# A change to a kernel

A Trainium2 kernel in raw Bass. Each change is traced through the code before it is run; then its result is given, and at the end why.

## The inputs

From the reference program:

~~~python
kernel_name = 'mk_seq_preln_d4_jaxref_r8_07a5ff'
~~~

The reference program's inputs, by name, type and shape:

~~~text
L0_attn_x: float32 [16, 256, 128]
L0_attn_Wqkv: float32 [384, 128]
L0_attn_Wproj: float32 [128, 128]
L0_attn_bproj: float32 [128]
L0_ffn_w_gate: int32 [384, 128]
L0_ffn_w_up: int32 [384, 128]
L0_ffn_w_down: int32 [128, 384]
L1_attn_Wqkv: float32 [128, 384]
L1_attn_bqkv: float32 [384]
L1_attn_Wout: float32 [128, 128]
L1_attn_bout: float32 [128]
L1_ffn_router_w: float32 [16, 128]
L1_ffn_correction_bias: float32 [16]
L1_ffn_gate_w: float32 [16, 128, 32]
L1_ffn_up_w: float32 [16, 128, 32]
L1_ffn_down_w: float32 [16, 32, 128]
L1_ffn_shared_gate_w: float32 [256, 128]
L1_ffn_shared_up_w: float32 [256, 128]
L1_ffn_shared_down_w: float32 [128, 256]
L2_attn_in_proj_w: float32 [128, 128]
L2_attn_conv_w: float32 [128, 1, 4]
L2_attn_conv_b: float32 [128]
L2_attn_W_q: float32 [128, 128]
L2_attn_W_k: float32 [128, 128]
L2_attn_W_v: float32 [128, 128]
L2_attn_W_alpha: float32 [128, 128]
L2_attn_b_alpha: float32 [128]
L2_attn_W_beta: float32 [128, 128]
L2_attn_b_beta: float32 [128]
L2_attn_out_proj_w: float32 [128, 128]
L2_ffn_W1: float32 [512, 128]
L2_ffn_b1: float32 [512]
L2_ffn_W2: float32 [128, 512]
L2_ffn_b2: float32 [128]
L3_attn_Wr: float32 [128, 2]
L3_attn_br: float32 [2]
L3_attn_step_bias: float32 [3]
L3_attn_ln1_g: float32 [128]
L3_attn_ln1_b: float32 [128]
L3_attn_ln2_g: float32 [128]
L3_attn_ln2_b: float32 [128]
L3_attn_ls1: float32 [128]
L3_attn_ls2: float32 [128]
L3_attn_Wqkv: float32 [128, 384]
L3_attn_Wout: float32 [128, 128]
L3_attn_Wgate: float32 [128, 128]
L3_attn_Win_ssm: float32 [128, 256]
L3_attn_conv_w: float32 [128, 1, 4]
L3_attn_conv_b: float32 [128]
L3_attn_Wout_ssm: float32 [128, 128]
L3_attn_Wg: float32 [128, 8]
L3_attn_W1: float32 [8, 128, 256]
L3_attn_W2: float32 [8, 256, 128]
L3_attn_W3: float32 [8, 128, 256]
L3_ffn_router_kernel_DE: float32 [128, 8]
L3_ffn_kernel_gating_EDF: float32 [8, 128, 256]
L3_ffn_kernel_up_EDF: float32 [8, 128, 256]
L3_ffn_kernel_down_EFD: float32 [8, 256, 128]
~~~

## The kernel

This version passes the check below. Parts that the changes do not touch are left out, as marked.

~~~python
from contextlib import ExitStack
import numpy as np
import concourse.bass as bass
from concourse import mybir
F32 = mybir.dt.float32
F32R = mybir.dt.float32r
BF16 = mybir.dt.bfloat16
I32 = mybir.dt.int32
ALU = mybir.AluOpType
ACT = mybir.ActivationFunctionType
AX = mybir.AxisListType
P = 128
BATCH, T, C = 16, 256, 128
TILES = BATCH * T // P
BLK = 512
NBLK = BATCH * T // BLK
H, HD = 16, 8
# ... lines 18 to 39 left out
        self.sem, self.per, self.base = sem, per, base
    def at(self, it, k=None):
# ... lines 42 to 53 left out
class Kernel:
# ... lines 55 to 59 left out
        self.ps = ctx.enter_context(nc.psum_tensor("ps", [P, 8, 512], F32))
# ... lines 61 to 65 left out
        self.scr2 = self.sb("scr2", [P, 9728])
# ... lines 67 to 80 left out
        self.neghalf = self.sb("neghalf", [P, 64])
# ... lines 82 to 87 left out
        self.combine = self.sb("combine", [P, TILES, 16])
        self.small = self.sb("small", [P, 512])
# ... lines 90 to 93 left out
    def sb(self, name, shape, dt=F32):
        return self.ctx.enter_context(self.nc.sbuf_tensor(name, shape, dt))
    def sem(self, name):
        self.nsem += 1
        return self.ctx.enter_context(self.nc.semaphore(name))
    def signals(self, blocks, **per):
        found = {}
        for name, n in per.items():
            if name not in self.events:
                self.events[name] = [self.sem(name), 1 if name in PRIMED else 0]
            sem, base = self.events[name]
            found[name] = Signal(sem, n, base)
            self.events[name][1] = base + n * blocks
        return found
# ... lines 108 to 114 left out
    def carve(self, *shapes, base=None):
        out, at = [], 0
        base = self.scr if base is None else base
        for s in shapes:
            n = int(np.prod(s))
            v = base[:, at:at + n]
            if len(s) == 2:
                v = v.rearrange("p (a b) -> p a b", b=s[1])
            elif len(s) == 3:
                v = v.rearrange("p (a b c) -> p a b c", b=s[1], c=s[2])
            elif len(s) == 4:
                v = v.rearrange("p (a b c d) -> p a b c d", b=s[1], c=s[2], d=s[3])
            out.append(v)
            at += n
        assert at <= base.shape[1], (at, base.shape)
        return out
# ... lines 131 to 144 left out
class Norm:
    def __init__(self, k, tiles, bank, router=None, tail_t=None, scale=None, shift=None, src=None):
        self.k, self.J, self.bank, self.router, self.tail_t = k, tiles, bank, router, tail_t
        self.scale, self.shift, self.src = scale, shift, src
# ... lines 149 to 167 left out
            dve.wait_ge(self.e["turned"].sem, self.e["turned"].at(it - 1))
# ... lines 169 to 198 left out
        ins.then_inc(self.e["turned"].sem, 1)
# ... lines 200 to 209 left out
    def act(self, act, it):
        k = self.k
        act.wait_ge(self.e["turned"].sem, self.e["turned"].at(it))
        src = k.ps[:, self.bank, 0:self.J * P]
# ... lines 214 to 221 left out
        if self.scale is None:
            act.activation(dst, src, ACT.Copy).then_inc(self.e["xt_ready"].sem, 1)
        else:
            act.activation(dst, src, ACT.Identity, bias=self.shift, scale=self.scale).then_inc(self.e["xt_ready"].sem, 1)
# ... lines 226 to 264 left out
def phase_linear_attention(k):
    nc, ps, w, cst = k.nc, k.ps, k.w["l0"], k.w["const"]
# ... lines 267 to 269 left out
    xs, qneg, kneg, phq, phk, vb, bd, ksb, rden, oT, tmp = k.carve(
        (512,), (512,), (4, 128), (512,), (4, 128), (4, 129), (2, 128), (2, 128), (512,), (512,), (4, 128),
        base=k.scr2)
# ... lines 273 to 285 left out
    def pe(pe):
# ... lines 287 to 306 left out
        def late(it, stage):
            if stage == 0:
# ... lines 309 to 314 left out
                ins.then_inc(e["out_ready"].sem, 1)
# ... lines 316 to 325 left out
    def act(act):
        def body(it, late):
            for n, t in enumerate((qneg, kneg)):
                act.wait_ge(e["neg_ready"].sem, e["neg_ready"].at(it, n + 1))
                act.activation(t, t, ACT.Exp).then_inc(e["exp_ready"].sem, 1)
# ... lines 331 to 334 left out
            act.activation(vb[:, :, 0:128].rearrange("p (b t) c -> p b t c", b=2), kpart(128),
                           ACT.Copy).then_inc(e["v_ready"].sem, 1)
            late()
        over_late(act, NBLK, body, lambda it: ln.act(act, it))
    def dve(dve):
        dve.wait_ge(k.arrive["l0"], 16)
        def body(it, late):
# ... lines 342 to 347 left out
            if begun(it):
                dve.wait_ge(e["out_ready"].sem, e["out_ready"].at(it - 1))
# ... lines 350 to 362 left out
        def late(it, stage):
            if stage == 0:
                dve.wait_ge(e["out_ready"].sem, e["out_ready"].at(it))
# ... lines 366 to 371 left out
                dve.tensor_tensor(oT, ps[:, 4, :], rden, ALU.mult).then_inc(e["norm_ready"].sem, 1)
            if stage == 1:
# ... lines 374 to 378 left out
                xb = k.X[:, bass.ts(it, 4), :]
# ... lines 380 to 386 left out
def phase_ffn(k, w, chunks, per_y, func=ACT.Silu, b1=None, comb_t=None, routed=0, comb=None, finish=None, ln=None,
              pre=None, store=None, consts=None):
    nc, ps = k.nc, k.ps
# ... lines 390 to 396 left out
    read, normed, turned, routes = (1, 4, 6, 8) if outs > 1 else (-1, 1, 2, 4)
# ... lines 398 to 548 left out
def tiles4(ap):
    return ap.rearrange("p (j c) -> p j c", c=P)
def row4(ap, n=4):
    return ap.rearrange("p (a c) -> p a c", a=1).broadcast_to([P, n, ap.shape[1]])
# ... lines 553 to 569 left out
def spread_last(ap, m):
    return ap.rearrange("p (n a) -> p n a", a=1).broadcast_to([P, ap.shape[1], m])
def phase_route_groups(k, comb_t):
    nc, ps, cst, w = k.nc, k.ps, k.w["const"], k.w["l1f"]
# ... lines 574 to 577 left out
    def act(act):
        act.wait_ge(e["bounded"].sem, e["bounded"].at(0))
        act.activation(expn, expn, ACT.Exp, scale=-1.0).then_inc(e["score_exp"].sem, 1)
        def body(it):
            act.wait_ge(t["comb_turned"].sem, t["comb_turned"].at(it))
            act.activation(comb_t[0:16, bass.ts(it, BLK)], ps[0:16, 0, :], ACT.Copy).then_inc(t["comb_kept"].sem, 1)
# ... lines 584 to 594 left out
    def pool(pool):
        pool.wait_ge(e["combined"].sem, e["combined"].at(0))
        def body(it):
# ... lines 598 to 600 left out
            pool.tensor_copy(stage, k.combine[:, bass.ts(it, 4), :]).then_inc(t["staged"].sem, 1)
# ... lines 602 to 645 left out
def phase_route_two(k, renormalise):
    cst = k.w["const"]
# ... lines 648 to 652 left out
    def act(act):
        act.wait_ge(e["shifted"].sem, e["shifted"].at(0))
        act.activation(v, v, ACT.Exp).then_inc(e["prob_exp"].sem, 1)
        if soft:
            act.wait_ge(s["gap_ready"].sem, s["gap_ready"].at(0))
            act.activation(pair[:, 0, :], pair[:, 0, :], ACT.Exp).then_inc(s["gap_exp"].sem, 1)
    def dve(dve):
        dve.tensor_reduce(top[:, 0:TILES], k.logits[:, :, 0:8], AX.X, ALU.max)
        dve.drain()
        dve.tensor_tensor(v, k.logits[:, :, 0:8], spread_last(top[:, 0:TILES], 8),
                          ALU.subtract).then_inc(e["shifted"].sem, 1)
# ... lines 664 to 675 left out
        if soft:
            dve.tensor_reduce(pair[:, 1, :], v, AX.X, ALU.max)
            dve.drain()
            dve.tensor_tensor(pair[:, 0, :], pair[:, 1, :], pair[:, 0, :], ALU.subtract).then_inc(s["gap_ready"].sem, 1)
# ... lines 680 to 716 left out
        (2, 4, 256), (2, 4, 256), (2, 4, 256), (2, 256), (2, 2, 4, 32), (2, 2, 128), base=k.scr_r))
class AttentionConstants:
# ... lines 719 to 721 left out
    def sp(self, sp):
# ... lines 723 to 725 left out
        if self.biased:
            for n, src in enumerate(("bq", "bk")):
                for r in range(4):
                    for g in range(4):
                        at = 64 * (g // 2) + 16 * r + g % 2
                        sp.dma_start(bqk[at:at + 15:2, n:n + 1], w[src][32 * g:32 * g + 8, r:r + 1]).then_inc(
# ... lines 732 to 745 left out
        for n, src in enumerate(("wq", "wk")):
# ... lines 747 to 785 left out
    for it in range(n):
# ... lines 787 to 789 left out
def phase_attention(k, name, w, biased, causal, finish, ln):
    nc, ps, cst = k.nc, k.ps, k.w["const"]
# ... lines 792 to 795 left out
    PT, on, oT, tmp = k.carve((2, 4, 512), (2, 128), (256,), (2, 128), base=k.scr)
# ... lines 797 to 808 left out
    def sp(sp):
        for c in range(BATCH):
            for half in range(2):
# ... lines 812 to 816 left out
                for n, dst, parts in ((0, qa, (0, 0, 1, 1)), (1, ka, (2, 3, 2, 3))):
                    for slot in range(4):
                        sp.dma_start(dst[slot:P:4, c % 2, 2 * half:2 * half + 2, :].bitcast(F32),
                                     split[64 * half:64 * half + 64, c % 2, parts[slot], :].bitcast(F32)).then_inc(sig.sem, 16)
    def pool(pool):
        def combined(c, half):
# ... lines 823 to 833 left out
            pool.tensor_tensor(comb[:, half, :, :, 8:16], four, comb[:, half, :, :, 0:8].bitcast(F32),
                               ALU.subtract).then_inc(e["comb_ready"].sem, 1)
# ... lines 836 to 843 left out
    def pe(pe):
# ... lines 845 to 876 left out
        def scores(c, p, turn):
# ... lines 878 to 894 left out
            if turn == 4 and causal:
                for a in range(2):
                    pe.matmul(ps[:, 2 * x + a, 0:P], i100, mnat[:, 0:P], start=False, stop=True, skip_group_check=True)
                    ins = pe.matmul(ps[:, 2 * x + a, 384:512], i100, mnat[:, 384:512], start=False, stop=True,
                                    skip_group_check=True)
                ins.then_inc(e["nat_ready"].sem, 1)
        def values(c, g, kt):
            if kt == 0:
                pe.wait_ge(e["prob_ready"].sem, e["prob_ready"].at(c, 2 * g + 2))
                if g == 0:
                    pe.wait_ge(e["v_kept"].sem, e["v_kept"].at(c))
                    if has(c - 1):
                        pe.wait_ge(e["o_kept"].sem, e["o_kept"].at(c - 1))
# ... lines 908 to 914 left out
        def turn_values(c):
            pe.wait_ge(e["o_kept"].sem, e["o_kept"].at(c))
# ... lines 917 to 922 left out
            ins.then_inc(e["o_turned"].sem, 1)
# ... lines 924 to 1011 left out
    def act(act):
        def exponentials(b, s):
# ... lines 1014 to 1019 left out
            act.activation(PT[:, g % 2, 2 * x:2 * x + 2, :], ps[:, 4:6, :],
                           ACT.Exp).then_inc(e["prob_ready"].sem, 1)
# ... lines 1022 to 1029 left out
        def keep_maxima(c, half):
# ... lines 1031 to 1037 left out
            act.activation(mt[:, half, :], ps[:, 7, 0:256], ACT.Copy).then_inc(e["mt_kept"].sem, 1)
# ... lines 1039 to 1046 left out
        def keep_sums(c):
            act.wait_ge(e["pv_done"].sem, e["pv_done"].at(c))
            if has(c - 1):
                act.wait_ge(e["o_turned"].sem, e["o_turned"].at(c - 1))
            act.activation(ob, ps[:, 6, :], ACT.Copy).then_inc(e["o_kept"].sem, 1)
# ... lines 1052 to 1060 left out
        def keep_logits(c):
            act.wait_ge(ln.e["logits_ready"].sem, ln.e["logits_ready"].at(c))
            n = ln.router.shape[1]
            act.activation(k.logits[:, 2 * c:2 * c + 2, 0:n], ps[:, 7, 256:256 + 2 * n].rearrange("p (j n) -> p j n", n=n),
                           ACT.Copy).then_inc(ln.e["logits_read"].sem, 1)
# ... lines 1066 to 1085 left out
    def dve(dve):
# ... lines 1087 to 1099 left out
        def low(c):
            if has(c - 2):
                dve.wait_ge(here(c, 0).sem, here(c, 0).at(c // 2 - 1))
                dve.wait_ge(here(c, 1).sem, here(c, 1).at(c // 2 - 1))
            dve.wait_ge(e["qk_high"].sem, e["qk_high"].at(c))
            for n in range(2):
                dve.scalar_tensor_tensor(split[:, c % 2, 2 * n + 1, :], ps[:, 7, n * 256:n * 256 + 256], bqk[:, n:n + 1],
                                         split[:, c % 2, 2 * n, :].bitcast(F32), ALU.add,
                                         ALU.subtract).then_inc(e["qk_split"].sem, 1)
        def normalised(c):
            dve.wait_ge(e["o_turned"].sem, e["o_turned"].at(c))
            if has(c - 1):
                dve.wait_ge(e["heads_turned"].sem, e["heads_turned"].at(c - 1))
            turned = ps[:, 7, :].rearrange("p (n a u d) -> p n a u d", a=8, u=2, d=HD)
# ... lines 1114 to 1140 left out
    dve.drain()
def two(ap):
    return ap.rearrange("p (s t) -> p s t", s=2)
def phase_delta_inputs(k, qkv, alpha, beta):
    nc, ps, w = k.nc, k.ps, k.w["l2a"]
# ... lines 1146 to 1152 stand in the diff
            if begun(it):
                pe.wait_ge(e["conv_ready"].sem, e["conv_ready"].at(it - 1))
            pe.matmul(ps[:, 0, :], w["win"], k.XT[:, bass.ts(it, BLK)], start=True,
                      stop=True).then_inc(e["xp_ready"].sem, 1)
            late()
# ... lines 1158 to 1167 left out
    def act(act):
# ... lines 1169 to 1171 left out
            late()
        def late(it):
            act.wait_ge(e["five_ready"].sem, e["five_ready"].at(it))
            act.activation(sq, ps[:, 1:5, 0:256], ACT.Square).then_inc(e["squares"].sem, 1)
            act.wait_ge(e["gates_ready"].sem, e["gates_ready"].at(it))
# ... lines 1177 to 1186 stand in the diff
        def body(it, late):
            dve.wait_ge(e["xp_ready"].sem, e["xp_ready"].at(it))
            conv_taps(dve, two(c), two(ps[:, 0, :]), w["cw"], w["cb"])
            dve.drain().then_inc(e["conv_ready"].sem, 1)
            late()
# ... lines 1192 to 1194 left out
        def late(it):
            dve.wait_ge(e["five_ready"].sem, e["five_ready"].at(it))
            dve.tensor_tensor(gz[:, 1], tiles4(ps[:, 5, :]), row4(w["bb"]), ALU.add)
            dve.wait_ge(e["squares"].sem, e["squares"].at(it))
            dve.tensor_tensor(gz[:, 0], ps[:, 1:5, 384:512], row4(w["ba"]), ALU.add).then_inc(e["gates_ready"].sem, 1)
            dve.tensor_reduce(n2.rearrange("p a b -> p (a b)"), sq.rearrange("p a (b d) -> p (a b) d", d=64), AX.X, ALU.add)
            dve.drain()
            dve.tensor_scalar(n2, n2, 1e-24, None, ALU.max).then_inc(e["norms_ready"].sem, 1)
            dve.wait_ge(e["gates_kept"].sem, e["gates_kept"].at(it))
            dve.tensor_reduce(ab, gz.rearrange("p a j (h d) -> p (a j h) d", d=64), AX.X, ALU.add)
            dve.drain()
            dve.tensor_scalar(alpha[:, bass.ts(it, 4), :], ab[:, 0:8].rearrange("p (j h) -> p j h", h=2), 1.0 / 64, None,
# ... lines 1207 to 1223 stand in the diff
    k.add_phase(pe=pe, act=act, pool=pool, dve=dve)
def phase_decays(k, alpha, la, gam):
    ps, cst = k.ps, k.w["const"]
    e = k.signals(1, clamped=1, logs=1, log_sums=1)
    def dve(dve):
        dve.tensor_scalar(alpha, alpha, 1e-19, None, ALU.max).then_inc(e["clamped"].sem, 1)
    def act(act):
        act.wait_ge(e["clamped"].sem, e["clamped"].at(0))
        act.activation(la, alpha, ACT.Ln).then_inc(e["logs"].sem, 1)
        act.wait_ge(e["log_sums"].sem, e["log_sums"].at(0))
        act.activation(gam, ps[:, 0, 0:128].rearrange("p (a b) -> p a b", a=2), ACT.Exp)
    def pe(pe):
        pe.wait_ge(e["logs"].sem, e["logs"].at(0))
        flat = la.rearrange("p t h -> p (t h)")
        pe.matmul(ps[:, 0, 0:64], cst["upinc"], flat, start=True, stop=True)
        pe.matmul(ps[:, 0, 64:128], cst["gt"], flat, start=True, stop=True).then_inc(e["log_sums"].sem, 1)
    k.add_phase(dve=dve, act=act, pe=pe)
# ... lines 1241 to 1258 stand in the diff
        return 2 * t + h
    def hs(h):
# ... lines 1261 to 1268 stand in the diff
        return slice(4 * it, 4 * it + 4)
    def chunk(ap, c):
# ... lines 1271 to 1347 stand in the diff
            for n in range(4):
                for a in range(2):
                    small(block(2 * hf + 1, n, a), Y0[parts[a], 4 * hf + n, :], eye[parts[a], :], n == 0, (64 * a, 64 * a))
            for n in range(4):
                for a in range(2):
                    ins = small(block(2 * hf + 1, 4 + n, a), eye[parts[a], :], Y0[parts[a], 4 * hf + n, :], False,
                                (64 * a, 64 * a))
            ins.then_inc(e["xy_ready"].sem, 1)
        def apply_low(it, l, hf):
            wait(pe, "xy_kept", it, 2 * (l - 1) + hf + 1)
            if l == 1:
# ... lines 1359 to 1365 stand in the diff
            wait(pe, "lx_masked", it, 2 * (l - 1) + hf + 1)
            for n in range(4):
                for a in range(2 if l < LV - 1 else 1):
                    y = Y0[parts[a], 4 * hf + n, :] if l == 1 else XY[parts[a], hf, 1, n, :]
                    small(block(2 * hf + 1, n, a), y, T1[parts[a], 4 * hf + n, :], False, (64 * a, 64 * a))
            for n in range(4):
                for a in range(2):
                    y = Y0[parts[a], 4 * hf + n, :] if l == 1 else XY[parts[a], hf, 1, n, :]
                    ins = small(block(2 * hf + 1, 4 + n, a), T1[parts[a], 4 * hf + n, :], y, False, (64 * a, 64 * a))
            ins.then_inc(e["xy_ready"].sem, 1)
# ... lines 1376 to 1382 stand in the diff
            wait(pe, "below_kept", it, hf + 1)
            for n in range(4):
                un = 4 * hf + n
                ins = small(block(2 * hf, n, 0), T1[parts[1], un, :], XTm[parts[1], un, 64:128], True, (64, 0), True)
            ins.then_inc(e["corner_ready"].sem, 1)
        def first_values(v):
            wait(pe, "corner_kept", v)
            wait(pe, "out_read", v - 1)
# ... lines 1391 to 1395 left out
        def state(v):
            wait(pe, "u0_kept", v)
            wait(pe, "wkt_ready", v)
            if there(v - 2):
                pe.wait_ge(ln.e["xt_ready"].sem, ln.e["xt_ready"].at(v - 2))
            for b in range(2):
                ins = pe.matmul(ps[:, 7, b * P:(b + 1) * P], wkt[:, b, :], U[:, 2 * b, :], start=True, stop=True)
# ... lines 1403 to 1435 stand in the diff
                ins = pe.matmul(ps[:, 6, t * P:(t + 1) * P], oT[:, t * P:(t + 1) * P], w["wout"], start=True, stop=True)
            ins.then_inc(e["out_ready"].sem, 1)
        def gap(it, n):
            a, v, z = it + 1, it - 1, it - 2
            if there(v):
                if n == 1:
                    first_values(v)
                if n == 2:
                    state(v)
                if n == 3:
# ... lines 1446 to 1466 stand in the diff
            for hf in range(2):
                if there(it - 1):
                    apply_below(it - 1, hf)
                if there(it):
                    deposit(it, hf)
            for hf in range(2):
                if there(it - 1):
# ... lines 1474 to 1482 left out
        for it in range(-1, NBLK + 2):
            window(it)
    def act(act):
        def four(bank, n, rows):
            return ps[rows, bank, 256 * n:256 * n + 256].rearrange("p (n c) -> p n c", c=64)
        def keep_xy(it, l, hf):
            wait(act, "xy_ready", it, 2 * l + hf + 1)
# ... lines 1490 to 1493 left out
            else:
                if hf == 0:
                    wait(act, "u1_ready", it - 1)
                act.activation(XY[parts[0], hf, 0], four(2 * hf + 1, 0, parts[0]), ACT.Copy)
                for a in range(2):
                    ins = act.activation(XTm[parts[a], units(hf), 64 * a:64 * a + 64], four(2 * hf + 1, 1, parts[a]), ACT.Copy)
            ins.then_inc(e["xy_kept"].sem, 1)
        def keep_corner(it, hf):
# ... lines 1502 to 1528 stand in the diff
                ln.act(act, z)
# ... lines 1530 to 1544 stand in the diff
                    keep_xy(it, 0, hf)
            for hf in range(2):
                if there(it - 1):
                    keep_corner(it - 1, hf)
            gap(it, 0)
            for l in range(1, LV):
                for hf in range(2):
                    gap(it, 2 * l - 1 + hf)
                    if there(it):
                        keep_xy(it, l, hf)
        for it in range(-1, NBLK + 3):
            window(it)
    def dve(dve):
# ... lines 1558 to 1561 left out
            dve.tensor_copy(eye[parts[a], :], cst["ident"][parts[a], c])
# ... lines 1563 to 1569 left out
        def mask_level(it, l, hf):
            wait(dve, "lx_ready", it, 2 * (l - 1) + hf + 1)
            if l > 1:
                wait(dve, "xy_ready", it, 2 * (l - 1) + hf + 1)
            else:
                wait(dve, "corner_ready", it - 1, hf + 1)
            dve.tensor_tensor(T1[:, units(hf), :], raw(hf), row4(levels[:, l - 1, :]),
                              ALU.mult).then_inc(e["lx_masked"].sem, 1)
        def keep_below(it, hf):
# ... lines 1579 to 1665 stand in the diff
                        mask_level(it, l, hf)
                    gap(it, 2 * l - 1 + hf)
        for it in range(-1, NBLK + 2):
            window(it)
    k.add_phase(pe=pe, act=act, dve=dve, pool=pool)
def phase_ternary(k, names):
    ps, cst, w = k.ps, k.w["const"], k.w["l2f"]
    e = k.signals(len(names), abs_rows=1, abs_sum=1)
# ... lines 1674 to 1702 left out
def phase_mix_inputs(k, xp, ssm, gate, wsum, rest):
    nc, ps, w, cst = k.nc, k.ps, k.w["l3a"], k.w["const"]
# ... lines 1705 to 1735 left out
    def act(act):
        def body(it):
# ... lines 1738 to 1742 left out
            act.activation(gg, tiles4(ps[:, 2, :]), ACT.Sigmoid).then_inc(e["g_gate"].sem, 1)
# ... lines 1744 to 1792 left out
def eight_layers(nc, dram):
    with ExitStack() as ctx:
        k = Kernel(nc, ctx, dram)
        region = lambda at, n: k.region[:, at:at + n * TILES].rearrange("p (t c) -> p t c", t=TILES)
        X = k.X
        phase_setup(k)
        phase_linear_attention(k)
        def add_y(bias=None):
            def finish(dve, it, acc, tmp, e):
                y = tiles4(k.ps[:, 4, :])
                xb = X[:, bass.ts(it, 4), :]
# ... lines 1804 to 1814 left out
        def add_attention(dve, it, y, tmp, e):
            dve.tensor_tensor(tmp, y, row4(k.w["l1a"]["bout"], 2), ALU.add).then_inc(e["proj_read"].sem, 1)
            dve.drain()
            xb = X[:, bass.ts(it, 2), :]
# ... lines 1819 to 1827 left out
        qkv = region(0, 384)
        heads = lambda at: k.small[:, at:at + 64].rearrange("p (t h) -> p t h", h=2)
        alpha, beta, la = heads(0), heads(64), heads(128)
        gam = k.small[:, 192:320].rearrange("p (a b) -> p a b", a=2)
# ... lines 1832 to 1844 left out
        def blend(dve, it, y, tmp, e):
            tl = bass.ts(it, 2)
            dve.tensor_tensor(tmp, y, gate[:, tl, :], ALU.mult).then_inc(e["proj_read"].sem, 1)
# ... lines 1848 to 1854 left out
        phase_attention(k, "l3a", w, False, False, blend,
                        Norm(k, 2, 7, router=w["wg"], tail_t=tail_t, scale=w["g2"], shift=w["be2"],
                             src=lambda t: xp[:, t, :]))
# ... lines 1858 to 1879 left out
        def last(dve, it, acc, tmp, e):
            xb = X[:, bass.ts(it, 4), :]
# ... lines 1882 to 1892 left out
        block = ctx.enter_context(nc.Block())
# ... lines 1894 to 1908 left out
def phase_twice_normed(k, xp, consts):
    first = k.signals(NBLK, var1_ready=1, rstd1_ready=1)
    w = k.w["l3a"]
    ln = Norm(k, 4, 7, scale=w["g1"], shift=w["be1"], src=lambda t: xp[:, t, :])
    def dve(dve):
        def body(it):
# ... lines 1915 to 1922 left out
            dve.tensor_scalar_add(k.vare[:, :], k.mv[:, :, 1], LN_EPS).then_inc(first["var1_ready"].sem, 1)
            dve.wait_ge(first["rstd1_ready"].sem, first["rstd1_ready"].at(it))
# ... lines 1925 to 1928 left out
            xb = k.X[:, bass.ts(it, 4), :]
# ... lines 1930 to 1933 left out
    def pool(pool):
        def body(it):
            pool.wait_ge(first["var1_ready"].sem, first["var1_ready"].at(it))
            if begun(it):
                pool.wait_ge(ln.e["xn_ready"].sem, ln.e["xn_ready"].at(it - 1))
            pool.tensor_tensor(k.rstd[:, :], k.vare[:, :], k.neghalf[:, 0:4], ALU.pow).then_inc(first["rstd1_ready"].sem, 1)
# ... lines 1940 to 1979 left out
def layout(x):
# ... lines 1981 to 1983 left out
    qkv = g("L0_attn_Wqkv").T
    w["l0"] = dict(wq=qkv[:, 0:128], wkv=qkv[:, 128:384], wproj=g("L0_attn_Wproj").T, bproj=rows(g("L0_attn_bproj")))
    qkv, b = g("L1_attn_Wqkv"), g("L1_attn_bqkv")
# ... lines 1987 to 1989 left out
    flat = lambda m: m.transpose(1, 0, 2).reshape(P, -1)
# ... lines 1991 to 2002 left out
    qkv = g(n + "Wqkv")
# ... lines 2004 to 2034 left out
~~~

## The check

Each version is built for the chip and then run in the instruction-level simulator with its race detector on. The run must end, and the outputs must be finite and agree with the reference within bounds. A version can fail by a data race, a semaphore race, a deadlock, NaN or inf, wrong values, a read of memory that it has not written, or a refusal by the build. The simulator fills memory that was never written with NaN and refuses most reads of bytes that still belong to an earlier tile.

## Change 1, to the kernel above

~~~diff
--- before.py
+++ after.py
@@ -1146,7 +1146,7 @@
     e = k.signals(NBLK, xp_ready=1, conv_ready=1, conv_gate=1, xc_ready=1, five_ready=1, gates_ready=1,
                   gates_kept=1, squares=1, norms_ready=1, inverse_norms=1, five_read=1)
     c, sg, xc, gz, sq, n2, rn, ab = k.carve(
-        (512,), (512,), (512,), (2, 4, 128), (4, 256), (4, 4), (4, 4), (16,))
+        (512,), (512,), (512,), (2, 4, 128), (4, 256), (4, 4), (4, 6), (16,))
     def pe(pe):
         pe.wait_ge(k.arrive["l2a"], 16)
         def body(it, late):
@@ -1177,10 +1177,11 @@
             act.activation(gz, gz, ACT.Sigmoid).then_inc(e["gates_kept"].sem, 1)
         over_late(act, NBLK, body, late)
     def pool(pool):
+        pool.memset(rn[:, :, 4:6], 1.0)
+        pool.drain()
         def body(it):
             pool.wait_ge(e["norms_ready"].sem, e["norms_ready"].at(it))
-            pool.tensor_tensor(rn.rearrange("p a b -> p (a b)"), n2.rearrange("p a b -> p (a b)"), k.neghalf[:, 0:16],
-                               ALU.pow).then_inc(e["inverse_norms"].sem, 1)
+            pool.tensor_tensor(rn[:, :, 0:4], n2, k.neghalf[:, 0:16].rearrange("p (a b) -> p a b", b=4), ALU.pow).then_inc(e["inverse_norms"].sem, 1)
         over(pool, NBLK, body)
     def dve(dve):
         dve.wait_ge(k.arrive["l2a"], 16)
@@ -1207,17 +1208,13 @@
                               ALU.mult)
             dve.tensor_scalar(beta[:, bass.ts(it, 4), :], ab[:, 8:16].rearrange("p (j h) -> p j h", h=2), -1.0 / 64, None,
                               ALU.mult)
-            dve.tensor_scalar(ab[:, 8:16], ab[:, 8:16], 1.0 / 64, None, ALU.mult)
             dve.drain()
             dve.wait_ge(e["inverse_norms"].sem, e["inverse_norms"].at(it))
             for j in range(4):
                 t = it * 4 + j
-                dve.tensor_tensor(qkv[:, t, 0:256].rearrange("p (b d) -> p b d", d=64),
-                                  ps[:, 1 + j, 0:256].rearrange("p (b d) -> p b d", d=64), spread_last(rn[:, j, :], 64),
-                                  ALU.mult)
-                ins = dve.tensor_tensor(qkv[:, t, 256:384].rearrange("p (b d) -> p b d", d=64),
-                                        ps[:, 1 + j, 256:384].rearrange("p (b d) -> p b d", d=64),
-                                        spread_last(ab[:, 8 + 2 * j:10 + 2 * j], 64), ALU.mult)
+                ins = dve.tensor_tensor(qkv[:, t, :].rearrange("p (b d) -> p b d", d=64),
+                                        ps[:, 1 + j, 0:384].rearrange("p (b d) -> p b d", d=64),
+                                        spread_last(rn[:, j, :], 64), ALU.mult)
             ins.then_inc(e["five_read"].sem, 1)
             dve.drain()
         over_late(dve, NBLK, body, late)
@@ -1241,18 +1238,17 @@
 def phase_delta_rule(k, qkv, beta, la, gam):
     nc, ps, cst, w = k.nc, k.ps, k.w["const"], k.w["l2a"]
     LV = 6
-    e = k.signals(NBLK, bk_ready=1, slg_ready=1, ratio_sum=2, ratio_exp=2, ratio_ready=2, qk_turned=4, qk_kept=4,
-                  tri_made=2, low_kept=2, carried_kept=1, qk_made=2, qkt_kept=2, seed_ready=1, xy_ready=2 * LV, xy_kept=2 * LV,
+    e = k.signals(NBLK, sums_ready=1, fade_ready=1, dim_ready=1, ratio_sum=2, ratio_exp=2, ratio_ready=2, qk_turned=4,
+                  qk_kept=4, tri_made=2, tri_kept=4, seed_ready=1, xy_ready=2 * LV, xy_kept=2 * LV,
                   lx_ready=2 * (LV - 1), lx_masked=2 * (LV - 1), below_ready=2, below_kept=2, corner_ready=2,
                   corner_kept=2, wkt_ready=1, u0_ready=1, u0_kept=1, s_ready=1, s_kept=1, carry_ready=1, rhs_ready=1,
-                  qs_kept=1, u1_ready=1, u1_kept=1, o_ready=1, o_kept=1, o_turned=1, oT_kept=1, out_ready=1, out_read=1)
+                  u1_ready=1, u1_kept=1, o_ready=1, oT_kept=1, out_ready=1, out_read=1)
     ln = Norm(k, 4, 7)
-    bk, slg, ratio, low, below = k.carve((4, 128), (8, 128), (8, 128), (2, 8, 64), (2, 8, 64))
-    qkt, Y0, XY, T1, XTm, levels, first, eye, U, S, RQ, O, wkt, kqT, kqc0 = k.carve(
-        (2, 8, 128), (8, 64), (2, 2, 4, 64), (8, 64), (8, 128), (5, 64), (64,), (64,), (4, 128), (2, 128), (2, 2, 128),
-        (4, 128), (2, 128), (4, 3, 128), (2, 2, 128), base=k.scr2)
-    kqc = kqc0, k.combine.rearrange("p t c -> p (t c)").rearrange("p (b n c) -> p b n c", b=2, n=2)
-    oT = O.rearrange("p t c -> p (t c)")
+    slu, ratio, fade, kqo = k.carve((8, 128), (8, 128), (8, 128), (2, 2, 384))
+    tri, Y0, XY, T1, XTm, levels, first, eye, U, S, R, oT, wkt, dim = k.carve(
+        (2, 8, 256), (8, 64), (2, 2, 4, 64), (8, 64), (8, 128), (5, 64), (64,), (64,), (4, 128), (2, 128), (2, 128),
+        (512,), (2, 128), (2, 128), base=k.scr2)
+    kqe = k.combine.rearrange("p t c -> p (t c)").rearrange("p (b c) -> p b c", b=2)
     parts = (slice(0, 64), slice(64, 128))
     masks = k.sem("level_masks"), k.sem("level_turned")
     def unit(t, h):
@@ -1261,8 +1257,6 @@
         return slice(64 * h, 64 * h + 64)
     def units(hf):
         return slice(4 * hf, 4 * hf + 4)
-    def by_head(ap):
-        return ap.rearrange("p (t h) c -> p h t c", h=2)
     def heads(ap):
         return ap.rearrange("p t (h d) -> p t h d", d=64)
     def tl(it):
@@ -1271,77 +1265,82 @@
         return ap.rearrange("p (b c) d -> p c b d", c=2)[:, c]
     def spread_heads(ap, n):
         return ap.rearrange("p t (h a) -> p t h a", a=1).broadcast_to([P, n, 2, 64])
+    def decays(n, v, c):
+        return chunk(gam[:, n, 8 * v:8 * v + 8].rearrange("p (t h) -> p t h", h=2), c)
+    def turned(a, t):
+        return kqe[:, t // 2, :] if t % 2 == 0 else kqo[:, a % 2, t // 2, :]
     def there(it):
         return 0 <= it < NBLK
     def wait(eng, name, it, n=None):
         if there(it):
             eng.wait_ge(e[name].sem, e[name].at(it, n))
     def pool(pool):
+        flat = beta.rearrange("p t h -> p (t h)")
+        pool.tensor_tensor(gam[:, 1], gam[:, 1], flat, ALU.mult)
+        pool.drain()
         def window(it):
             a, p, v, z = it + 2, it + 1, it, it - 2
             if there(z):
                 ln.pool(pool, z)
             if there(a):
                 wait(pool, "qk_turned", a - 1)
-                pool.tensor_tensor(heads(bk), heads(qkv[:, tl(a), 128:256]), spread_heads(beta[:, tl(a), :], 4),
-                                   ALU.mult).then_inc(e["bk_ready"].sem, 1)
+                pool.tensor_tensor(heads(dim), heads(chunk(qkv[:, tl(a), 0:128], 1)), spread_heads(decays(0, a, 1), 2),
+                                   ALU.mult).then_inc(e["dim_ready"].sem, 1)
             if there(v):
                 wait(pool, "s_ready", v - 1)
-                decay = gam[:, 1, 8 * v:8 * v + 8].rearrange("p (t h) -> p t h", h=2)
-                pool.tensor_tensor(heads(wkt), heads(chunk(qkv[:, tl(v), 128:256], 0)),
-                                   spread_heads(decay.rearrange("p (b c) h -> p c b h", c=2)[:, 0], 2),
+                pool.tensor_tensor(heads(wkt), heads(chunk(qkv[:, tl(v), 128:256], 0)), spread_heads(decays(1, v, 0), 2),
                                    ALU.mult).then_inc(e["wkt_ready"].sem, 1)
             if there(p):
-                for h in range(2):
-                    wait(pool, "ratio_exp", p, h + 1)
-                    r = by_head(ratio)[:, h]
-                    pool.tensor_tensor(r, r, row4(cst["upinc"]), ALU.mult).then_inc(e["ratio_ready"].sem, 1)
-                wait(pool, "qk_kept", p)
-                wait(pool, "carry_ready", p - 2)
-                pool.tensor_copy(kqc[p % 2], kqT.rearrange("p (b c) n d -> p c b n d", c=2)[:, 1, :, 1:3, :]).then_inc(
-                    e["carried_kept"].sem, 1)
+                for c in range(2):
+                    wait(pool, "ratio_exp", p, c + 1)
+                    if c == 0:
+                        pool.drain()
+                    pool.tensor_tensor(ratio[:, units(c)], ratio[:, units(c)], fade[:, units(c)],
+                                       ALU.mult).then_inc(e["ratio_ready"].sem, 1)
             if there(a):
                 wait(pool, "ratio_sum", a - 1)
                 logs = la[:, tl(a), :].rearrange("p t h -> p (t h)")
-                pool.tensor_tensor(slg, row4(cst["gt"], 8), spread_last(logs, P), ALU.mult).then_inc(e["slg_ready"].sem, 1)
+                pool.tensor_tensor(slu, row4(cst["upinc"], 8), spread_last(logs, P), ALU.mult).then_inc(e["sums_ready"].sem, 1)
+                pool.drain()
+                rates = beta[:, tl(a), :].rearrange("p t h -> p (t h)")
+                pool.tensor_tensor(fade, row4(cst["upinc"], 8), spread_last(rates, P), ALU.mult)
         for it in range(-2, NBLK + 2):
             window(it)
     def pe(pe):
         pe.transpose(ps[:, 7, 0:P], cst["lvl"][:, 0:P], cst["ident"]).then_inc(masks[1], 1)
         pe.wait_ge(masks[0], 1)
         def ratio_sums(a):
-            wait(pe, "slg_ready", a)
-            for h in range(2):
-                wait(pe, "qkt_kept", a - 1, h + 1)
-                for t in range(4):
-                    ins = pe.matmul(ps[:, 4 + h, t * P:(t + 1) * P], slg[:, unit(t, h), :], cst["upinc"],
-                                    start=True, stop=True)
-                ins.then_inc(e["ratio_sum"].sem, 1)
+            wait(pe, "sums_ready", a)
+            wait(pe, "tri_kept", a - 1)
+            for c in range(2):
+                pe.matmul(ps[:, 4 + c, :], cst["gt"], slu[:, units(c)].rearrange("p u c -> p (u c)"), start=True,
+                          stop=True).then_inc(e["ratio_sum"].sem, 1)
         def turn_qk(a, t):
-            if t == 0:
-                wait(pe, "bk_ready", a)
             if t < 2:
                 wait(pe, "ratio_exp", a, t + 1)
             else:
                 wait(pe, "qk_kept", a, t - 1)
-            for n, src in enumerate((qkv[:, 4 * a + t, 128:256], bk[:, t, :], qkv[:, 4 * a + t, 0:128])):
+            srcs = [qkv[:, 4 * a + t, 128:256], qkv[:, 4 * a + t, 0:128]]
+            if t % 2:
+                wait(pe, "dim_ready", a)
+                srcs.append(dim[:, t // 2, :])
+            for n, src in enumerate(srcs):
                 ins = pe.transpose(ps[:, 4 + t % 2, n * P:(n + 1) * P], src, cst["ident"])
             ins.then_inc(e["qk_turned"].sem, 1)
-        def squares(a, h, n, name):
-            for t in range(4):
-                ins = pe.matmul(ps[:, 4 + h, t * P:(t + 1) * P], kqT[hs(h), t, 0, :], kqT[hs(h), t, 1 + n, :],
-                                start=True, stop=True)
-            ins.then_inc(e[name].sem, 1)
-        def key_square(a, h):
+        def squares(a, c):
             wait(pe, "qk_kept", a)
-            squares(a, h, 0, "tri_made")
-        def query_square(a, h):
-            wait(pe, "low_kept", a, h + 1)
-            squares(a, h, 1, "qk_made")
+            wait(pe, "tri_kept", a, 2 * c)
+            for t in range(2 * c, 2 * c + 2):
+                for h in range(2):
+                    ins = pe.matmul(ps[:, 4 + h, 256 * (t % 2):256 * (t % 2) + 256], turned(a, t)[hs(h), 0:128],
+                                    turned(a, t)[hs(h), 0:256], start=True, stop=True)
+            ins.then_inc(e["tri_made"].sem, 1)
         def block(bank, n, a):
             return ps[parts[a], bank, n * 64:n * 64 + 64]
         def small(out, left, right, start, pos, stop=False):
             return pe.matmul(out, left, right, start=start, stop=stop, tile_position=pos, skip_group_check=True)
+        def low(it, un, a):
+            return tri[parts[a], it % 2, un, 64 * a:64 * a + 64]
         def deposit(it, hf):
             wait(pe, "seed_ready", it)
             wait(pe, "xy_kept", it - 1, 2 * (LV - 1) + hf + 1)
@@ -1359,7 +1358,7 @@
                 wait(pe, "corner_kept", it - 1, hf + 1)
             for n in range(4):
                 for a in range(2):
-                    ins = small(block(2 * hf, n, a), low[parts[a], it % 2, 4 * hf + n, :], XY[parts[a], hf, 0, n, :], True,
+                    ins = small(block(2 * hf, n, a), low(it, 4 * hf + n, a), XY[parts[a], hf, 0, n, :], True,
                                 (64 * a, 64 * a), True)
             ins.then_inc(e["lx_ready"].sem, 1)
         def grow(it, l, hf):
@@ -1376,7 +1375,7 @@
         def apply_below(it, hf):
             wait(pe, "xy_kept", it, 2 * (LV - 1) + hf + 1)
             for n in range(4):
-                ins = small(block(2 * hf, n, 1), below[parts[0], it % 2, 4 * hf + n, :], XY[parts[0], hf, 0, n, :], True,
+                ins = small(block(2 * hf, n, 1), tri[parts[0], it % 2, 4 * hf + n, 64:128], XY[parts[0], hf, 0, n, :], True,
                             (0, 64), True)
             ins.then_inc(e["below_ready"].sem, 1)
         def corner(it, hf):
@@ -1403,33 +1402,27 @@
             ins.then_inc(e["s_ready"].sem, 1)
         def carry(v):
             wait(pe, "s_kept", v)
-            wait(pe, "carried_kept", v)
-            for n in range(2):
-                for b in range(2):
-                    ins = pe.matmul(ps[:, 6, (2 * n + b) * P:(2 * n + b + 1) * P], kqc[v % 2][:, b, n, :],
-                                    S[:, b, :], start=True, stop=True)
+            for b in range(2):
+                pe.matmul(ps[:, 7, (2 + b) * P:(3 + b) * P], turned(v, 2 * b + 1)[:, 0:128], S[:, b, :], start=True,
+                          stop=True)
+            for b in range(2):
+                ins = pe.matmul(ps[:, 6, (2 * b + 1) * P:(2 * b + 2) * P], S[:, b, :], turned(v, 2 * b + 1)[:, 256:384],
+                                start=(b == 0), stop=False, skip_group_check=True)
             ins.then_inc(e["carry_ready"].sem, 1)
         def second_values(v):
             wait(pe, "rhs_ready", v)
             for b in range(2):
                 for h in range(2):
                     ins = pe.matmul(ps[:, 7, b * P + 64 * h:b * P + 64 * h + 64], XTm[:, unit(2 * b + 1, h), :],
-                                    RQ[:, 0, b, hs(h)], start=True, stop=True)
+                                    R[:, b, hs(h)], start=True, stop=True)
             ins.then_inc(e["u1_ready"].sem, 1)
         def outputs(v):
             wait(pe, "u1_kept", v)
-            wait(pe, "qs_kept", v)
-            wait(pe, "qkt_kept", v)
             for t in range(4):
                 for h in range(2):
-                    ins = pe.matmul(ps[:, 6, t * P + 64 * h:t * P + 64 * h + 64], qkt[:, v % 2, unit(t, h), :],
-                                    U[:, t, hs(h)], start=True, stop=True)
+                    ins = pe.matmul(ps[hs(h), 6, t * P:(t + 1) * P], U[:, t, hs(h)], tri[:, v % 2, unit(t, h), 128:256],
+                                    start=False, stop=False, tile_position=(0, 64 * h), skip_group_check=True)
             ins.then_inc(e["o_ready"].sem, 1)
-        def turn_outputs(v):
-            wait(pe, "o_kept", v)
-            for t in range(4):
-                ins = pe.transpose(ps[:, 7, t * P:(t + 1) * P], O[:, t, :], cst["ident"])
-            ins.then_inc(e["o_turned"].sem, 1)
         def project(v):
             wait(pe, "oT_kept", v)
             for t in range(4):
@@ -1446,21 +1439,20 @@
                     carry(v)
                 if n == 5:
                     second_values(v)
-                if n == 6:
+                if n == 7:
                     outputs(v)
-                if n == 7:
-                    turn_outputs(v)
                 if n == 9:
                     project(v)
             if there(a):
                 if n == 0:
                     ratio_sums(a)
-                if 2 <= n <= 5:
+                if n in (2, 3):
                     turn_qk(a, n - 2)
-                if n in (7, 8):
-                    key_square(a, n - 7)
-                if n in (9, 10):
-                    query_square(a, n - 9)
+                if n == 4:
+                    turn_qk(a, 2)
+                    turn_qk(a, 3)
+                if n in (6, 8):
+                    squares(a, (n - 6) // 2)
             if there(z) and n == 10:
                 ln.pe(pe, z)
         def window(it):
@@ -1502,27 +1494,29 @@
             wait(act, "corner_ready", it, hf + 1)
             act.activation(XTm[parts[0], units(hf), 64:128], four(2 * hf, 0, parts[0]),
                            ACT.Copy).then_inc(e["corner_kept"].sem, 1)
-        def ratios(a, h):
-            wait(act, "ratio_sum", a, h + 1)
-            wait(act, "qkt_kept", a - 1)
-            act.activation(by_head(ratio)[:, h], tiles4(ps[:, 4 + h, :]), ACT.Exp).then_inc(e["ratio_exp"].sem, 1)
+        def ratios(a, c):
+            wait(act, "ratio_sum", a, c + 1)
+            wait(act, "tri_kept", a - 1)
+            act.activation(ratio[:, units(c)].rearrange("p u c -> p (u c)"), ps[:, 4 + c, :],
+                           ACT.Exp).then_inc(e["ratio_exp"].sem, 1)
         def keep_qk(a, t):
             wait(act, "qk_turned", a, t + 1)
             if t == 0:
-                wait(act, "qk_made", a - 1)
-                wait(act, "carried_kept", a - 1)
-            act.activation(kqT[:, t].rearrange("p n c -> p (n c)"), ps[:, 4 + t % 2, 0:384],
-                           ACT.Copy).then_inc(e["qk_kept"].sem, 1)
+                wait(act, "tri_made", a - 1)
+            if t == 1:
+                wait(act, "carry_ready", a - 2)
+            n = 384 if t % 2 else 256
+            act.activation(turned(a, t), ps[:, 4 + t % 2, 0:n], ACT.Copy).then_inc(e["qk_kept"].sem, 1)
         def keep_values(v, c):
             name = "u%d_" % c
             wait(act, name + "ready", v)
             if c == 0:
                 wait(act, "o_ready", v - 1)
             act.activation(chunk(U, c), tiles4(ps[:, 6 + c, 0:256]), ACT.Copy).then_inc(e[name + "kept"].sem, 1)
-        def keep_turned(v):
-            wait(act, "o_turned", v)
+        def keep_outputs(v):
+            wait(act, "o_ready", v)
             wait(act, "out_ready", v - 1)
-            act.activation(oT, ps[:, 7, :], ACT.Copy).then_inc(e["oT_kept"].sem, 1)
+            act.activation(oT, ps[:, 6, :], ACT.Copy).then_inc(e["oT_kept"].sem, 1)
         def gap(it, n):
             a, v, z = it + 1, it - 1, it - 3
             if n == 0 and there(z):
@@ -1530,15 +1524,18 @@
             if there(a):
                 if n in (1, 2):
                     ratios(a, n - 1)
-                if 3 <= n <= 6:
-                    keep_qk(a, n - 3)
+                if n == 3:
+                    keep_qk(a, 0)
+                    keep_qk(a, 1)
+                if n in (4, 5):
+                    keep_qk(a, n - 2)
             if there(v):
                 if n == 1:
                     keep_values(v, 0)
                 if n == 6:
                     keep_values(v, 1)
                 if n == 8:
-                    keep_turned(v)
+                    keep_outputs(v)
         def window(it):
             for hf in range(2):
                 if there(it):
@@ -1579,87 +1576,62 @@
             wait(dve, "below_ready", it, hf + 1)
             wait(dve, "xy_ready", it, 2 * (LV - 1) + hf + 1)
             dve.tensor_copy(T1[parts[1], units(hf), :], raw(hf)[parts[1]]).then_inc(e["below_kept"].sem, 1)
-        def triangles(a, h):
-            wait(dve, "tri_made", a, h + 1)
-            wait(dve, "ratio_ready", a, h + 1)
+        def triangles(a, c):
+            wait(dve, "tri_made", a, c + 1)
+            wait(dve, "ratio_ready", a, c + 1)
             wait(dve, "below_ready", a - 2)
-            lt, rt = tiles4(ps[:, 4 + h, :]), by_head(ratio)[:, h]
-            for s in range(2):
-                c = slice(64 * s, 64 * s + 64)
-                dve.tensor_tensor(by_head(low[:, a % 2])[parts[s], h], lt[parts[s], :, c], rt[parts[s], :, c], ALU.mult)
-            dve.tensor_tensor(by_head(below[:, a % 2])[parts[0], h], lt[parts[0], :, 64:128], rt[parts[0], :, 64:128],
-                              ALU.mult).then_inc(e["low_kept"].sem, 1)
+            wait(dve, "o_ready", a - 2)
+            for h in range(2):
+                one_head = lambda ap: ap.rearrange("p (t h) c -> p h t c", h=2)[:, h]
+                out = one_head(tri[:, a % 2, units(c)]).rearrange("p t (n c) -> p t n c", n=2)
+                decay = one_head(ratio[:, units(c)]).rearrange("p t (n c) -> p t n c", n=1).broadcast_to([P, 2, 2, P])
+                dve.tensor_tensor(out, ps[:, 4 + h, :].rearrange("p (t n c) -> p t n c", t=2, n=2), decay,
+                                  ALU.mult).then_inc(e["tri_kept"].sem, 1)
         def seeds(a):
             wait(dve, "xy_ready", a - 1, 4)
             dve.drain()
-            dve.tensor_tensor(Y0, low[:, a % 2], row4(first, 8), ALU.mult)
+            for s in range(2):
+                dve.tensor_tensor(Y0[parts[s]], tri[parts[s], a % 2, :, 64 * s:64 * s + 64],
+                                  row4(first, 8)[parts[s]], ALU.mult)
             dve.drain()
             dve.tensor_tensor(Y0, Y0, row4(eye, 8), ALU.add).then_inc(e["seed_ready"].sem, 1)
-        def query_triangle(a, h):
-            wait(dve, "qk_made", a, h + 1)
-            wait(dve, "o_ready", a - 2)
-            dve.tensor_tensor(by_head(qkt[:, a % 2])[:, h], tiles4(ps[:, 4 + h, :]), by_head(ratio)[:, h],
-                              ALU.mult).then_inc(e["qkt_kept"].sem, 1)
         def keep_state(v):
             wait(dve, "s_ready", v)
             wait(dve, "carry_ready", v - 1)
             dve.tensor_tensor(S, tiles4(ps[:, 7, 0:256]), row4(cst["bd64"], 2), ALU.mult).then_inc(e["s_kept"].sem, 1)
-        def carried(v, n):
-            decay = gam[:, 0, 8 * v:8 * v + 8].rearrange("p (t h) -> p t h", h=2)
-            if n == 0:
-                wait(dve, "carry_ready", v)
-                wait(dve, "u1_ready", v - 1)
-            ins = dve.tensor_tensor(heads(RQ[:, n]), heads(tiles4(ps[:, 6, 256 * n:256 * n + 256])),
-                                    spread_heads(decay.rearrange("p (b c) h -> p c b h", c=2)[:, 1], 2), ALU.mult)
-            if n == 0:
-                dve.drain()
-                dve.tensor_tensor(RQ[:, 0], chunk(qkv[:, tl(v), 256:384], 1), RQ[:, 0],
-                                  ALU.add).then_inc(e["rhs_ready"].sem, 1)
-            else:
-                ins.then_inc(e["qs_kept"].sem, 1)
-        def keep_outputs(v):
-            wait(dve, "o_ready", v)
-            wait(dve, "out_ready", v - 1)
-            o4 = tiles4(ps[:, 6, :])
-            dve.tensor_copy(chunk(O, 0), chunk(o4, 0))
-            dve.tensor_tensor(chunk(O, 1), chunk(o4, 1), RQ[:, 1], ALU.add)
-            dve.drain().then_inc(e["o_kept"].sem, 1)
-        def add_rows(v):
+        def carried(v):
+            wait(dve, "carry_ready", v)
+            wait(dve, "u1_ready", v - 1)
+            dve.tensor_tensor(heads(R), heads(tiles4(ps[:, 7, 256:512])), spread_heads(decays(0, v, 1), 2), ALU.mult)
+            dve.drain()
+            dve.tensor_tensor(R, chunk(qkv[:, tl(v), 256:384], 1), R, ALU.add).then_inc(e["rhs_ready"].sem, 1)
+        def subtract_rows(v):
             wait(dve, "out_ready", v)
             xb = k.X[:, tl(v), :]
-            dve.tensor_tensor(xb, xb, tiles4(ps[:, 6, :]), ALU.add)
+            dve.tensor_tensor(xb, xb, tiles4(ps[:, 6, :]), ALU.subtract)
             dve.drain().then_inc(e["out_read"].sem, 1)
         def gap(it, n):
             a, v, z = it + 1, it - 1, it - 2
-            if n == 0:
-                if there(it):
-                    query_triangle(it, 1)
             if n == 1 and there(z):
                 ln.stats(dve, z)
             if there(v):
                 if n == 2:
                     keep_state(v)
-                if n in (3, 4):
-                    carried(v, n - 3)
+                if n == 3:
+                    carried(v)
             if n == 5 and there(z):
                 ln.normalise(dve, z)
-            if there(v):
-                if n == 6:
-                    keep_outputs(v)
             if there(a):
-                if n in (7, 8):
-                    triangles(a, n - 7)
+                if n in (6, 8):
+                    triangles(a, (n - 6) // 2)
                 if n == 9:
                     seeds(a)
-                if n == 10:
-                    query_triangle(a, 0)
             if there(v) and n == 10:
-                add_rows(v)
+                subtract_rows(v)
         def window(it):
             for hf in range(2):
                 if there(it - 1):
                     keep_below(it - 1, hf)
-            gap(it, 0)
             for l in range(1, LV):
                 for hf in range(2):
                     if there(it):
~~~

### Trace

1. The diff, hunk by hunk.
 - `phase_delta_inputs` carve: `rn` grows from (4,4) to (4,6).
 - Pool there: a memset of `rn[:, :, 4:6]` to 1.0, a drain, and the pow written into `rn[:, :, 0:4]`.
 - DVE there: the scaling of `ab[:, 8:16]` goes, and one multiply over 384 columns replaces two, so v is no longer scaled by beta.
 - `phase_delta_rule` head: new signals, carve and helpers.
 - Pool: `gam[:, 1]` times beta, `dim`, `fade`, a new ratio product.
 - PE: banks 4 and 5 regrouped; carry and outputs accumulate in bank 6; the output transpose goes.
 - ACT: `keep_qk`, `ratios`, `keep_outputs`.
 - DVE: `triangles`, `seeds`, `carried`, `subtract_rows`, a new gap schedule.

2. Space. The inputs carve is 1536+1024+1024+16+24+16 = 3640 columns. `k.scr` already holds 4608 (512+4·1024), and the new delta carve is 3·1024+1536 = 4608. In `scr2`: 4096+512+1024+512+1024+320+64+64+512+256+256+512+256+256 = 9664, under 9728. `kqe` views the 512 columns of `combine` as 2×256.

3. Does `rn[:, j, :]` hold six written values? Columns 4:6 come from the memset, followed by `pool.drain()`; columns 0:4 come from the pow that carries `inverse_norms`, on which DVE waits. The next pow waits `norms_ready`, which follows the previous body's closing `dve.drain()`. The shapes match: [P,4,4] for pow, [P,6,64] for the multiply. Removing the `ab` scaling loses no reader, since only the old v multiply used it.

4. Algebra. Old: u = beta·(v − …), with `beta` stored negative. New: w = v + Σ (−beta_j)·decay·(k_j·k_i)·w_j. `fade` is `upinc` times beta spread along columns, so row j (the partition) carries beta_j. `squares` uses k as lhsT, so its output row is also j. `wkt` uses `gam[:, 1]`, now times negative beta, so S is negated. R = v + decay·k·S has the right sign. The q products are negated too, and `subtract_rows` subtracts. The product `gt`ᵀ·(`upinc`·log) equals the old (`gt`·log)ᵀ·`upinc`. The result is equivalent.

5. Transposed outputs. `outputs` puts Uᵀ·tri at `ps[hs(h), 6, t*P…]`: 64 output partitions, K = 128, position (0, 64h), matching the start partition. The result is oᵀ, which ACT copies straight to `oT` as the lhsT of `project`. The carry part is S as lhsT times `turned(v, 2b+1)[:, 256:384]`, giving d by i, in slot 2b+1. `dim` is q times the decay of chunk 1, so the old `qs` scaling is included.

6. Does accumulation in bank 6 start clean? By the Trainium skill's PSUM page, a first matmul clears the written bits of the whole bank on the quadrants it writes. Carry b=0 (`start=(b == 0)`, 128 partitions) clears all of bank 6 and writes columns 128:256. b=1 finds clear bits and overwrites 384:512. Outputs with t=0 and 2 overwrite; t=1 and 3 add to the carry. The stale u0 in 0:128 is overwritten. Between gap 3 and gap 7, PE otherwise writes banks 7, 4, 5 and the small banks 0 to 3, none of them bank 6. `deposit` already relies on the same clearing with `n == 0`.

7. Bank 6 and 7 collisions. Carry follows `s_kept`, and state before it waited `u0_kept`, so ACT has finished with bank 6 and DVE with bank 7. DVE reads 7 (256:512) after `carry_ready`; `second_values` waits `rhs_ready`. Outputs wait `u1_kept`. ACT reads 6 after `o_ready`, `project` waits `oT_kept`, DVE reads after `out_ready`, and `first_values` waits `out_read` of v−1. Each handover has a wait.

8. Banks 4 and 5. `ratio_sums` waits `tri_kept(a-1)`, all four. turn 0 and 1 wait `ratio_exp` 1 and 2; turn 2 and 3 wait `qk_kept` 1 and 2; `squares` c=0 waits all four `qk_kept`; c=1 waits `tri_kept(a, 2)`, both heads' reads of c=0. Row tiles h=0 and h=1 write different banks. For c=0 the wait is `at(a, 0)`; the body of `at` is left out, and the `k=None` default fits a zero count meaning all earlier blocks.

9. Buffers reused.
 - `kqe` (single): `keep_qk` t=0 waits `tri_made(a-1)`.
 - `kqo[a % 2]`: t=1 waits `carry_ready(a-2)`, and t=3 follows on ACT.
 - `dim`: waits `qk_turned(a-1)`.
 - `tri[a % 2]`: waits `below_ready` and `o_ready` of a−2, covering low, below and outputs.
 - `ratio`: ACT waits `tri_kept(a-1)`.
 - `slu`: waits `ratio_sum(a-1)`.
 - `fade`: written after the drain behind the ratio products, and read in the next window after the c=0 drain.

 Does `outputs(v)` see a finished `tri` without the old wait? `seeds` drains DVE before `seed_ready`, and `deposit(v)` on PE waited for that.

10. Deadlock, middle trip it=3: a=4, v=2. ACT gap 3 keeps t=0 and t=1; t=1 needs `carry_ready(2)` and `qk_turned` 2, both issued in PE gap 3. PE carry needs DVE gap 2. PE gap 4 then gets `qk_kept` 1 and 2. DVE gap 6 waits `o_ready(2)`, which PE issues only in gap 7. Is that circular? DVE has done `mask_level(3, 3, 1)` but not `mask_level(3, 4, 0)`. PE gap 7 needs `u1_kept` from ACT gap 6, which needs PE gap 5 and DVE gap 3. A cycle would need PE to run `grow(3, 4, 0)` before gap 7. That loop is left out; the nine missing lines fit `apply_low`, `gap`, `grow` in that order, where `grow` follows and no cycle closes. This is not proved from print.

11. The rest of that trip: squares c=1 at PE gap 8 needs `tri_kept` 2 from DVE gap 6; DVE gap 8 follows. ACT gap 8 needs PE gap 7, PE gap 9 needs ACT gap 8, and DVE gap 10 needs PE gap 9. Pool for window 3 multiplies ratio(4) after `qk_turned(4)` (PE gap 4), before DVE gap 6 needs it; `dim_ready(4)` came in pool window 2. First trip it=−1: a=0, waits on negative blocks vanish, and pool at −2 supplied `dim`, `slu` and `fade`. Last trip: a is out of range, so v and z drain.

12. The remaining pieces. `triangles`' operands are [P,2,2,128], with one PSUM input. `seeds` starts all operands on partition 0 or 64, so the quadrants agree. `fade_ready` is declared, never incremented and never waited on. Pool's early reads of `beta` and `gam` have the same footing as the old unwaited reads of `qkv` and `beta`; the phase join lines are left out.

13. Weighing. No certain fault was found. The riskiest new access is the accumulation of carry and outputs in bank 6, closed by `start=(b == 0)`. The remaining doubt is the DVE gap 6 wait on `o_ready`, whose PE loop is unseen, and `at(a, 0)`. The forecast is a pass, with deadlock the next likeliest.

Verdict before the run: it passes the check (chance of passing: 82 in 100).

### Result

The version passed the check. It also gave the right result on a Trainium2 chip.

## Why change 1 passed

A near version deadlocked:

~~~text
DeadlockException: Deadlock detected!
simulate(): machine quiescent with 18 timeline(s) still parked — deadlock:
  core 0 I-13624: parked on SemWait { wait: SyncWait { sync_type: semaphore, id: 215, ant_name: Some("o_ready"), wait_mode: sem_ge_imm, wait_value: Some(1), wait_reg: None }, receive_overhead_ns: 8 }
  core 0 I-17031: parked on SemWait { wait: SyncWait { sync_type: semaphore, id: 200, ant_name: Some("lx_ready"), wait_mode: sem_ge_imm, wait_value: Some(15), wait_reg: None }, receive_overhead_ns: 11 }
[cut]
~~~

From that version to this one:

~~~diff
--- before.py
+++ after.py
@@ -1404,6 +1404,9 @@
             wait(pe, "s_kept", v)
             for b in range(2):
-                ins = pe.matmul(ps[:, 6, b * P:(b + 1) * P], turned(v, 2 * b + 1)[:, 0:128], S[:, b, :], start=True,
-                                stop=True)
+                pe.matmul(ps[:, 7, (2 + b) * P:(3 + b) * P], turned(v, 2 * b + 1)[:, 0:128], S[:, b, :], start=True,
+                          stop=True)
+            for b in range(2):
+                ins = pe.matmul(ps[:, 6, (2 * b + 1) * P:(2 * b + 2) * P], S[:, b, :], turned(v, 2 * b + 1)[:, 256:384],
+                                start=(b == 0), stop=False, skip_group_check=True)
             ins.then_inc(e["carry_ready"].sem, 1)
         def second_values(v):
@@ -1416,7 +1419,4 @@
         def outputs(v):
             wait(pe, "u1_kept", v)
-            for b in range(2):
-                pe.matmul(ps[:, 6, (2 * b + 1) * P:(2 * b + 2) * P], S[:, b, :], turned(v, 2 * b + 1)[:, 256:384],
-                          start=(b == 0), stop=False, skip_group_check=True)
             for t in range(4):
                 for h in range(2):
@@ -1505,5 +1505,5 @@
                 wait(act, "tri_made", a - 1)
             if t == 1:
-                wait(act, "o_ready", a - 2)
+                wait(act, "carry_ready", a - 2)
             n = 384 if t % 2 else 256
             act.activation(turned(a, t), ps[:, 4 + t % 2, 0:n], ACT.Copy).then_inc(e["qk_kept"].sem, 1)
@@ -1598,10 +1598,10 @@
         def keep_state(v):
             wait(dve, "s_ready", v)
-            wait(dve, "o_ready", v - 1)
+            wait(dve, "carry_ready", v - 1)
             dve.tensor_tensor(S, tiles4(ps[:, 7, 0:256]), row4(cst["bd64"], 2), ALU.mult).then_inc(e["s_kept"].sem, 1)
         def carried(v):
             wait(dve, "carry_ready", v)
             wait(dve, "u1_ready", v - 1)
-            dve.tensor_tensor(heads(R), heads(tiles4(ps[:, 6, 0:256])), spread_heads(decays(0, v, 1), 2), ALU.mult)
+            dve.tensor_tensor(heads(R), heads(tiles4(ps[:, 7, 256:512])), spread_heads(decays(0, v, 1), 2), ALU.mult)
             dve.drain()
             dve.tensor_tensor(R, chunk(qkv[:, tl(v), 256:384], 1), R, ALU.add).then_inc(e["rhs_ready"].sem, 1)
~~~

The easiest place to break was the reuse of `kqo[a % 2]`. ACT may refill it for block a only after PE has finished reading block a−2, and a−2 equals v in the same window.

The near version waited there with `wait(act, "o_ready", a - 2)`, because its `outputs` still read `turned(v, 2 * b + 1)[:, 256:384]`. That wait stands in `keep_qk(a, 1)` at ACT gap 3. `o_ready(v)` comes from `outputs` at PE gap 7, which waits `u1_kept(v)`, and ACT gives that only at gap 6. ACT thus waits for its own later instruction.

The message fits: `o_ready` ≥ 1 is block 0, so a = 2 and it = 1. `lx_ready` ≥ 15 is 10 + 5, DVE's `mask_level(1, 3, 0)`. PE is then likely stuck in gap 4, where `turn_qk(a, 3)` wants `qk_kept` 2. The message prints no engine names.

This version moves the last read of `kqo` into `carry`, so `wait(act, "carry_ready", a - 2)` suffices. PE issues `carry` in gap 3, before `turn_qk(a, 1)`, after `s_kept` from DVE gap 2, and nothing there needs a later ACT gap. The rule, that an engine cannot wait for what follows its own later work, comes from the code's order; the message confirms it.

The trace in hindsight. Steps 9 and 10 decided it: `carry_ready(a-2)` guards `kqo`, and that signal is issued in PE gap 3, ahead of what ACT still owes. Step 13 named the bank 6 accumulation as the riskiest access, while the near version's failure lay in the `kqo` wait that step 9 closed in one line. Step 10 guessed the order `apply_low`, `gap`, `grow` from nine left-out lines, and step 8 guessed at `at(a, 0)`; the simulator pass settles that neither blocks or races there. Step 12 leaned on left-out phase joins, which the pass also covers for the simulator. The separate correct chip run supports the bank 6 clearing of step 6.

To carry over. When a buffer's reuse wait is changed in a software-pipelined kernel, follow the awaited signal back through its producers and check that none of them needs a later instruction of the waiting engine. Moving the last read earlier, as into `carry` here, also allows an earlier signal to guard the reuse.
